# A change to a kernel

A Trainium2 kernel in Tile. Each change is traced through the code before it is run; then its result is given, and at the end why.

## The inputs

The reference program's inputs, by name, type and shape:

~~~text
L0_attn_input_tensor: float32 [8, 512, 256]
L0_attn_ln_gamma: float32 [256]
L0_attn_ln_beta: float32 [256]
L0_attn_W_in: float32 [256, 1160]
L0_attn_b_in: float32 [1160]
L0_attn_A_log: float32 [8]
L0_attn_D_skip: float32 [8]
L0_attn_dt_bias: float32 [8]
L0_attn_W_out: float32 [512, 256]
L0_attn_b_out: float32 [256]
L0_ffn_Wq: float32 [256, 256]
L0_ffn_bq: float32 [256]
L0_ffn_Wk: float32 [256, 256]
L0_ffn_bk: float32 [256]
L0_ffn_Wv: float32 [256, 256]
L0_ffn_bv: float32 [256]
L0_ffn_Wo: float32 [256, 256]
L0_ffn_bo: float32 [256]
L0_ffn_router_w: float32 [256, 1]
L0_ffn_router_b: float32 [1]
L0_ffn_W1: float32 [4, 256, 1024]
L0_ffn_b1: float32 [4, 1024]
L0_ffn_W2: float32 [4, 1024, 256]
L0_ffn_b2: float32 [4, 256]
L0_ffn_ln1_g: float32 [256]
L0_ffn_ln1_b: float32 [256]
L0_ffn_ln2_g: float32 [256]
L0_ffn_ln2_b: float32 [256]
~~~

## The kernel

This version passes the check below. Parts that the changes do not touch are left out, as marked.

~~~python
from contextlib import ExitStack
import concourse.bass as bass
import concourse.tile as tile
from concourse import mybir
from concourse.masks import make_identity, make_upper_triangular, make_lower_triangular
from concourse._compat import with_exitstack
F32 = mybir.dt.float32
FR = mybir.dt.float32r
BF = mybir.dt.bfloat16
I32 = mybir.dt.int32
AF = mybir.ActivationFunctionType
ALU = mybir.AluOpType
AX = mybir.AxisListType
P = 128
DM = 256
KD = DM // P
BATCH = 8
SEQ = 512
NC = SEQ // P
INNER = 512
STATE = 64
MH = 8
MHD = INNER // MH
PROJ = 2 * INNER + 2 * STATE + MH
AH = 16
AD = DM // AH
SLOT = 32
NG = AH * SLOT // P
GH = P // SLOT
NE = 4
DFF = 1024
NF = DFF // P
EPS = 1e-5
R_GAM = 0
R_BET = 2
R_BQ = 4
R_BK = 6
R_BV = 8
R_BIN = 10
R_ALL = 19
@with_exitstack
def mamba_attention_experts(ctx: ExitStack, tc: tile.TileContext, x, ln_g, ln_b, W_in, b_in, A_log, D_skip, dt_bias, W_out,
# ... lines 43 to 45 left out
    PSUM = bass.MemoryType.PSUM
    cp = ctx.enter_context(tc.tile_pool(name="const", bufs=1))
    small = ctx.enter_context(tc.tile_pool(name="small", bufs=3))
    def const(shape, name, dtype=F32, pool=cp):
        return pool.tile(shape, dtype, tag=name, name=name)
# ... lines 51 to 53 left out
    NT = BATCH * NC + NE - 1
    ystack = ExitStack()
    yp = ystack.enter_context(tc.tile_pool(name="ypool", bufs=1, side="right"))
    Y = [const([P, NC, DM + 1], f"y{b}", pool=yp) for b in range(BATCH)]
    KEY = const([P, BATCH * NC], "KEY")
    ROW = const([P, BATCH * NC], "ROW", I32)
    TE, TE1, TE2, TE3 = (const([1, NT], f"TE{i}", I32) for i in range(4))
    drs = ctx.enter_context(tc.tile_pool(name="d_sorted", bufs=1, space=bass.MemoryType.DRAM))
    SX = drs.tile([NT * P, DM + 1], F32, tag="SX", name="SX")
    def Yx(b):
        return Y[b][:, :, 0:DM]
    ident = const([P, P], "ident")
    make_identity(nc, ident)
    mhalf = const([P, NC], "mhalf")
    nc.gpsimd.memset(mhalf, -0.5)
    col = const([P, R_ALL], "col")
    def bcast(vec, n, name, pool=cp):
        t = const([P, n], name, pool=pool)
        nc.scalar.dma_start(out=t, in_=vec.partition_broadcast(P))
        return t
# ... lines 74 to 78 left out
    def over_tiles(t):
        return t[:, None, :].to_broadcast([P, NC, DM])
    def moments(src, tag):
        st = small.tile([P, NC, 6], F32, tag="bn_st", name=f"st_{tag}")
        mv = small.tile([P, NC, 2], F32, tag="bn_mv", name=f"mv_{tag}")
        for c in range(NC):
            nc.vector.bn_stats(st[:, c, :], src[:, c, :])
            nc.vector.bn_aggr(mv[:, c, :], st[:, c, :])
        ve = small.tile([P, NC], F32, tag="bn_ve", name=f"ve_{tag}")
        nc.vector.tensor_scalar(ve, mv[:, :, 1], EPS, None, ALU.add)
        rstd = small.tile([P, NC], F32, tag="bn_rs", name=f"rs_{tag}")
        nc.gpsimd.tensor_tensor(rstd, ve, mhalf, ALU.pow)
        return mv, rstd
    def normalize(dst, src, tag):
        mv, rstd = moments(src, tag)
        for c in range(NC):
            nc.vector.tensor_scalar(dst[:, c, :], src[:, c, :], mv[:, c, 0:1], rstd[:, c : c + 1], ALU.subtract, ALU.mult)
    MV = const([P, BATCH, NC, 2], "MV")
    RS = const([P, BATCH, NC], "RS")
    R2 = const([P, BATCH, NC], "R2")
    DTL = const([P, BATCH * NC, MH], "DTL")
    DLOG = [drs.tile([2, BATCH * NC * MH, P], F32, tag=f"DLOG{i}", name=f"DLOG{i}") for i in range(2)]
    with ExitStack() as p1:
        ew = p1.enter_context(tc.tile_pool(name="a_ew", bufs=1))
        eone = p1.enter_context(tc.tile_pool(name="a_eone", bufs=1))
        etwo = p1.enter_context(tc.tile_pool(name="a_etwo", bufs=2))
        w0 = p1.enter_context(tc.tile_pool(name="a_w0", bufs=1))
        wp = p1.enter_context(tc.tile_pool(name="a_w", bufs=1))
        one = p1.enter_context(tc.tile_pool(name="a_one", bufs=1))
        two = p1.enter_context(tc.tile_pool(name="a_two", bufs=2))
        three = p1.enter_context(tc.tile_pool(name="a_three", bufs=3))
        dr = p1.enter_context(tc.tile_pool(name="a_dram", bufs=2, space=bass.MemoryType.DRAM))
        ps_a = p1.enter_context(tc.tile_pool(name="ps_a", bufs=3, space=PSUM))
        ps_b = p1.enter_context(tc.tile_pool(name="ps_b", bufs=2, space=PSUM))
        ps_v = p1.enter_context(tc.tile_pool(name="ps_v", bufs=1, space=PSUM))
        ps_m = p1.enter_context(tc.tile_pool(name="ps_m", bufs=2, space=PSUM))
        def bank(pool, name):
            return pool.tile([P, 512], F32, tag="bank", name=name)
        def load_x(b):
            t = etwo.tile([P, NC, DM], F32, tag="x", name=f"x{b}")
            nc.sync.dma_start(out=t, in_=xv[b])
            return t
        first_x = load_x(0)
        def raw_weight(w, name):
            raw = etwo.tile([P, KD, DM], F32, tag="raw", name=f"raw_{name}")
            nc.sync.dma_start(out=raw, in_=w.rearrange("(k p) n -> p k n", p=P))
            return raw
        def split_weight(raw, name, scale=1.0, by_head=False):
            hi = const([P, KD, DM], f"{name}_h", FR, pool=ew)
            lo = const([P, KD, DM], f"{name}_l", FR, pool=ew)
# ... lines 129 to 149 left out
        ps = bank(ps_m, "ps_col")
# ... lines 151 to 166 left out
        bvr = etwo.tile([P, KD, P], F32, tag="raw", name="bvr")
        nc.vector.tensor_copy(bvr, col[:, R_BV : R_BV + KD, None].to_broadcast([P, KD, P]))
        ps = bank(ps_m, "ps_bo")
# ... lines 170 to 172 left out
        dtr = etwo.tile([P, KD, P], F32, tag="raw", name="dtr")
        nc.vector.tensor_copy(dtr, col[:, R_BET : R_BET + KD, None].to_broadcast([P, KD, P]))
        ps = bank(ps_m, "ps_dtb")
# ... lines 176 to 184 left out
        SQ = [[const([P, 8, SEQ], f"sq{i}{hf}", BF, pool=wp if i else w0) for hf in range(2)] for i in range(2)]
        SK = [[const([P, 8, SEQ], f"sk{i}{hf}", BF, pool=wp if i else w0) for hf in range(2)] for i in range(2)]
# ... lines 187 to 191 left out
        zrow = etwo.tile([P, DM + 1], F32, tag="raw", name="zrow")
# ... lines 193 to 200 left out
        def prepare(b):
            st = {}
            def norm():
                x = load_x(b) if b else first_x
                bn = small.tile([P, NC, 6], F32, tag="bn_st", name=f"st_x{b}")
# ... lines 206 to 208 left out
                ve = small.tile([P, NC], F32, tag="bn_ve", name=f"ve_x{b}")
                nc.vector.tensor_scalar(ve, MV[:, b, :, 1], EPS, None, ALU.add)
                nc.gpsimd.tensor_tensor(RS[:, b, :], ve, mhalf, ALU.pow)
                v2 = small.tile([P, NC], F32, tag="bn_v2", name=f"v2_{b}")
# ... lines 213 to 218 left out
                st["x"] = [(eone.tile([P, SEQ], FR, tag=f"xh{k}", name=f"xh{b}_{k}"), eone.tile([P, SEQ], FR, tag=f"xl{k}", name=f"xl{b}_{k}"))
                           for k in range(KD)]
                st["D"] = [dr.tile([3, DM, SEQ], BF, tag=f"D{i}", name=f"D{b}_{i}") for i in range(2)]
            def turn(k):
                ps = bank(ps_m, f"ps_t{b}_{k}")
                for c in range(NC):
                    nc.tensor.transpose(ps[:, c * P : (c + 1) * P], Y[b][:, c, k * P : (k + 1) * P], ident)
                hi, lo = st["x"][k]
                nc.scalar.copy(hi, ps)
                nc.vector.tensor_tensor(lo, ps, hi, ALU.subtract)
                if k == KD - 1:
                    nc.gpsimd.tensor_tensor(Yx(b), Yx(b), over_tiles(bo_bc), ALU.add)
            def project(i, hf):
                wh, wl = (Wq2, Wk2)[i]
                ps = bank(ps_m, f"ps_p{b}_{i}_{hf}")
                n = 0
                for k in range(KD):
                    for w, x in ((wh, 0), (wl, 0), (wh, 1)):
                        nc.tensor.matmul(ps, w[:, k, hf * P : (hf + 1) * P], st["x"][k][x], start=n == 0, stop=n == 3 * KD - 1)
                        n += 1
                r = (R_BQ, R_BK)[i] + hf
                parts = etwo.tile([P, 3, SEQ], BF, tag="qp", name=f"qp{b}_{i}_{hf}")
                rest = etwo.tile([P, SEQ], F32, tag="qr", name=f"qr{b}_{i}_{hf}")
                nc.scalar.activation(parts[:, 0, :], ps, AF.Identity, bias=col[:, r : r + 1])
                nc.vector.scalar_tensor_tensor(rest, ps, col[:, r : r + 1], parts[:, 0, :], ALU.add, ALU.subtract)
                nc.scalar.copy(parts[:, 1, :], rest)
                nc.gpsimd.tensor_tensor(parts[:, 2, :], rest, parts[:, 1, :], ALU.subtract)
                nc.sync.dma_start(out=st["D"][i][:, hf * P : (hf + 1) * P, :].rearrange("x p n -> p x n"), in_=parts)
            def values(cc):
                ps = bank(ps_m, f"ps_v{b}_{cc}")
                for c in range(2):
                    cs = slice((2 * cc + c) * P, (2 * cc + c + 1) * P)
                    n = 0
                    for k in range(KD):
                        for x, w in ((0, 0), (0, 1), (1, 0)):
                            nc.tensor.matmul(ps[:, c * DM : (c + 1) * DM], st["x"][k][x][:, cs], Wv2[w][:, k, :], start=n == 0, stop=n == 3 * KD - 1)
                            n += 1
                nc.scalar.copy(Vw[b % 2][:, 2 * cc : 2 * cc + 2, :, 0:AD], ps.rearrange("p (c h e) -> p c h e", c=2, e=AD))
# ... lines 257 to 269 left out
            def spread(i, hf):
                S = (SQ, SK)[i][b % 2][hf]
                D = st["D"][i][:, hf * P : (hf + 1) * P, :].rearrange("x (e h) n -> x e (h n)", e=AD)
                if i:
                    for r, n in ((0, 3), (3, 2), (5, 1)):
                        nc.sync.dma_start(out=S[16 * r : 16 * (r + n), :, :].rearrange("p h n -> p (h n)"), in_=D[0:n])
                else:
                    for r, n, x in ((0, 3, 0), (3, 2, 1), (5, 1, 2)):
                        src = D[x : x + 1].to_broadcast([n, AD, 8 * SEQ]) if n > 1 else D[x]
                        nc.sync.dma_start(out=S[16 * r : 16 * (r + n), :, :].rearrange("p h n -> p (h n)"), in_=src)
            return {"norm": norm, "turn": turn, "project": project, "values": values, "steps": steps, "spread": spread}
        def maxima(b):
            mx = [two.tile([P, NC, 8], F32, tag=f"mx{hf}", name=f"mx{b}_{hf}") for hf in range(2)]
            def unit(n):
                h, c = n // 4, n % 4
                ps = bank(ps_a, f"sa{b}_{n}")
                nc.tensor.matmul(ps, SQ[b % 2][h // 8][0:96, h % 8, c * P : (c + 1) * P], SK[b % 2][h // 8][0:96, h % 8, :],
                                 start=True, stop=True)
                nc.vector.tensor_reduce(mx[h // 8][:, c, h % 8 : h % 8 + 1], ps, AX.X, ALU.max, negate=True)
            def finish(hf):
                mp = two.tile([P, NC, 3, 8], BF, tag="mp", name=f"mp{b}_{hf}")
                rest = two.tile([P, NC, 8], F32, tag="mr", name=f"mr{b}_{hf}")
# ... lines 292 to 295 left out
                ps = ps_m.tile([P, 2, 512], BF, tag="bank", name=f"ps_mx{b}_{hf}")
                for c in range(NC):
                    nc.tensor.transpose(ps[0:24, 0, c * P : (c + 1) * P], mp[:, c, :, :].rearrange("p x h -> p (x h)"), identb)
                mt = two.tile([24, SEQ], BF, tag="mt", name=f"mt{b}_{hf}")
# ... lines 300 to 302 left out
        def outputs(b):
            st = {"N": dr.tile([GH, 2, AD, NG, SEQ], F32, tag="N", name=f"N{b}"), "R": dr.tile([AH, SEQ], F32, tag="R", name=f"R{b}")}
            def scores(g, c):
                ee = three.tile([P, GH, SEQ], F32, tag="ee", name=f"ee{b}_{g}_{c}")
                steps = []
                for j in range(GH):
                    def one_head(j=j):
                        h = 4 * g + j
                        ps = bank(ps_b, f"sb{b}_{g}_{c}_{j}")
                        nc.tensor.matmul(ps, SK[b % 2][h // 8][0:99, h % 8, c * P : (c + 1) * P], SQ[b % 2][h // 8][0:99, h % 8, :],
                                         start=True, stop=True)
                        nc.scalar.activation(ee[:, j, :], ps, AF.Exp)
                    steps.append(one_head)
                return ee, steps
            def av(g, c, ee):
                if c == 0:
                    st["acc"] = bank(ps_v, f"ps_av{b}_{g}")
                acc = st["acc"]
                for j in range(GH):
                    nc.tensor.matmul(acc[j * SLOT : (j + 1) * SLOT, :], Vw[b % 2][:, c, 4 * g + j, :], ee[:, j, :],
                                     start=c == 0, stop=c == NC - 1)
                if c == NC - 1:
                    U = two.tile([P, SEQ], F32, tag="U", name=f"U{b}_{g}")
                    nc.scalar.copy(U, acc)
                    nc.sync.dma_start(out=st["N"].rearrange("j s e g n -> (j s e) g n")[:, g, :], in_=U)
            def divide():
                N, R = st["N"], st["R"]
                st["a"] = one.tile([P, KD, SEQ], F32, tag="at", name=f"at{b}")
                for s in range(2):
                    nc.sync.dma_start(out=st["a"][64 * s : 64 * s + 64, :, :], in_=N[:, 0, :, 2 * s : 2 * s + 2, :])
                den = two.tile([P, 64], F32, tag="den", name=f"den{b}")
                nc.sync.dma_start(out=den, in_=N[:, 1, 0, :, :].rearrange("j g (x n) -> j g x n", x=8))
                nc.vector.reciprocal(den, den)
                nc.sync.dma_start(out=R.rearrange("h (x n) -> (h x) n", x=8), in_=den)
                rb = one.tile([P, KD, SEQ], F32, tag="rb", name=f"rb{b}")
                for s in range(2):
                    for j in range(GH):
                        nc.sync.dma_start(out=rb[64 * s + 16 * j : 64 * s + 16 * j + 16, :, :],
                                          in_=R[4 * j + 2 * s : 4 * j + 2 * s + 2, :].partition_broadcast(16))
                for k in range(KD):
                    nc.gpsimd.tensor_tensor(st["a"][:, k, :], st["a"][:, k, :], rb[:, k, :], ALU.mult)
            def out_proj(cc):
                ps = bank(ps_m, f"ps_wo{b}_{cc}")
                for c in range(2):
                    cs = slice((2 * cc + c) * P, (2 * cc + c + 1) * P)
                    for k in range(KD):
                        nc.tensor.matmul(ps[:, c * DM : (c + 1) * DM], st["a"][:, k, cs], Wo_sb[:, k, :], start=k == 0, stop=k == KD - 1)
                y = Yx(b)[:, 2 * cc : 2 * cc + 2, :]
                nc.vector.tensor_tensor(y, y, ps.rearrange("p (c d) -> p c d", c=2), ALU.add)
            def norm():
                normalize(Yx(b), Yx(b), f"a{b}")
                nc.gpsimd.tensor_tensor(Yx(b), Yx(b), over_tiles(g1_bc), ALU.mult)
                nc.gpsimd.tensor_tensor(Yx(b), Yx(b), over_tiles(b1_bc), ALU.add)
                prod = one.tile([P, DM], F32, tag="prod", name=f"prod{b}")
                for c in range(NC):
                    nc.vector.scalar_tensor_tensor(prod, Yx(b)[:, c, :], 1.0, rw_bc, ALU.mult, ALU.mult,
                                                   accum_out=KEY[:, b * NC + c : b * NC + c + 1])
            return {"scores": scores, "av": av, "divide": divide, "out_proj": out_proj, "norm": norm}
        def decays():
            TM = BATCH * NC * MH
            nc.scalar.activation(A_bc, A_bc, AF.Exp)
            nc.vector.tensor_scalar(A_bc, A_bc, -1.0, None, ALU.mult)
            triU = etwo.tile([P, P], F32, tag="raw", name="triU")
            make_upper_triangular(nc, triU, val=1.0, diag=True)
            nc.gpsimd.memset(triU[0:64, 64:128], 0.0)
            xd = DTL.rearrange("p t h -> p (t h)")
            pair = [etwo.tile([P, NC, TM], F32, tag="x", name=f"decay{i}") for i in range(2)]
            n, e, u, d = (pair[0][:, i, :] for i in range(4))
            m, ln, a = (pair[1][:, i, :] for i in range(3))
            nc.vector.scalar_tensor_tensor(n, xd, -1.0, xd, ALU.mult, ALU.min)
            nc.scalar.activation(e, n, AF.Exp)
            nc.vector.tensor_scalar(u, e, 1.0, None, ALU.add)
# ... lines 375 to 381 left out
            nc.vector.tensor_tensor(ln, ln, e, ALU.mult)
            nc.vector.scalar_tensor_tensor(u, xd, 0.0, ln, ALU.max, ALU.add)
            nc.vector.tensor_tensor(a.rearrange("p (t h) -> p t h", h=MH), u.rearrange("p (t h) -> p t h", h=MH),
                                    A_bc[:, None, :].to_broadcast([P, BATCH * NC, MH]), ALU.mult)
            nc.vector.tensor_scalar(u, u, 1e-38, None, ALU.max)
            nc.scalar.activation(ln, u, AF.Ln)
            parts = [etwo.tile([P, 2, 2, P], FR, tag="qp", name=f"dpart{i}") for i in range(2)]
            for g in range(2):
                gs = slice(g * P, (g + 1) * P)
                ps = bank(ps_m, f"ps_d{g}")
                nc.tensor.matmul(ps[:, 0:P], a[:, gs], triU, start=True, stop=True)
                nc.tensor.transpose(ps[:, P : 2 * P], ln[:, gs], ident)
                own = etwo.tile([P, 2, P], F32, tag="qr", name=f"own{g}")
                nc.vector.tensor_copy(own[:, 0, :], ps[:, 0:P])
                nc.vector.tensor_tensor(own[:, 1, :], ps[:, P : 2 * P], own[:, 0, :], ALU.subtract)
                for i in range(2):
                    nc.scalar.copy(parts[i][:, 0, g, :], own[:, i, :])
                    nc.vector.tensor_tensor(parts[i][:, 1, g, :], own[:, i, :], parts[i][:, 0, g, :], ALU.subtract)
            for i in range(2):
                for x in range(2):
                    nc.sync.dma_start(out=DLOG[i][x].rearrange("(g r) t -> r g t", g=2), in_=parts[i][:, x, :, :].bitcast(F32))
        made = {}
        def part(make, b):
            if (make, b) not in made:
                made[make, b] = make(b)
            return made[make, b]
        NGR = BATCH * NG
        LAG = 3
        todo = {}
        def at(s, f, *args):
            todo.setdefault(max(s, -LAG), []).append(lambda: f(*args))
        for b in range(BATCH):
            s0 = NG * b
            p, o = ({n: (lambda *a, m=m, b=b, n=n: part(m, b)[n](*a)) for n in names} for m, names in (
                (prepare, ("norm", "turn", "project", "values", "steps", "spread")), (outputs, ("divide", "out_proj", "norm"))))
            at(s0 - 8, p["norm"])
            at(s0 - 7, p["turn"], 0)
            at(s0 - 7, p["turn"], 1)
            at(s0 - 7, p["project"], 0, 0)
            at(s0 - 7, p["project"], 1, 0)
            at(s0 - 6, p["spread"], 0, 0)
            at(s0 - 6, p["spread"], 1, 0)
            at(s0 - 6, p["project"], 0, 1)
            at(s0 - 6, p["project"], 1, 1)
            at(s0 - 3, p["values"], 0)
            at(s0 - 4, p["spread"], 0, 1)
# ... lines 428 to 456 left out
    with ExitStack() as pr:
        rp = pr.enter_context(tc.tile_pool(name="route", bufs=1, side="right", reuse_waits="tile"))
        ps_r = pr.enter_context(tc.tile_pool(name="ps_r", bufs=1, space=PSUM, side="right", reuse_waits="tile"))
        N = BATCH * NC
        def rt(shape, name, dtype=F32):
            return const(shape, f"r_{name}", dtype, pool=rp)
# ... lines 463 to 467 left out
        nc.vector.tensor_tensor(up, kf, key, ALU.is_gt)
        nc.vector.tensor_tensor(kf, kf, up, ALU.subtract)
        nc.vector.tensor_copy(ki, kf)
        nc.vector.tensor_scalar(ki, ki, NE - 1, None, ALU.bitwise_and)
# ... lines 472 to 475 left out
        below = rt([P, P], "below")
        make_upper_triangular(nc, below, val=1.0, diag=False)
        ones = rt([P, P], "ones")
        nc.gpsimd.memset(ones, 1.0)
        ps = ps_r.tile([P, 2 * P], F32, tag="rank", name="ps_rank")
        flat = oh.rearrange("p e t -> p (e t)")
        nc.tensor.matmul(ps[:, 0:P], below, flat, start=True, stop=True)
        nc.tensor.matmul(ps[:, P : 2 * P], ones, flat, start=True, stop=True)
        count = rt([P, NE, N], "count")
        nc.vector.tensor_copy(count, ps[:, P : 2 * P].rearrange("p (e t) -> p e t", e=NE))
# ... lines 486 to 500 left out
        row = rt([P, NE, N], "row")
        nc.vector.tensor_tensor(row, cur, count, ALU.subtract)
        nc.vector.tensor_tensor(row, row, ps[:, 0:P].rearrange("p (e t) -> p e t", e=NE), ALU.add)
        nc.vector.scalar_tensor_tensor(row, base[:, 0:NE, None].to_broadcast([P, NE, N]), float(P), row, ALU.mult, ALU.add)
        nc.vector.tensor_tensor(row, row, oh, ALU.mult)
        rowf = rt([P, N], "rowf")
# ... lines 507 to 509 left out
        it, te, ge = rt([1, NT], "it"), rt([1, NT], "te"), rt([1, NT], "ge")
        nc.gpsimd.iota(TE, pattern=[[1, NT]], base=0, channel_multiplier=0)
        nc.vector.tensor_copy(it, TE)
        nc.vector.tensor_scalar(te, it, base[0:1, 1:2], None, ALU.is_ge)
# ... lines 514 to 520 left out
        for b in range(BATCH):
            for c in range(NC):
                t = b * NC + c
                nc.gpsimd.indirect_dma_start(out=SX[:, :], out_offset=bass.IndirectOffsetOnAxis(ap=ROW[:, t : t + 1], axis=0),
                                             in_=Y[b][:, c, :], in_offset=None)
    ystack.close()
    with ExitStack() as p1:
        def sb(name, bufs):
            return p1.enter_context(tc.tile_pool(name=name, bufs=bufs, reuse_waits="tile"))
        def psum(name, bufs):
            return p1.enter_context(tc.tile_pool(name=name, bufs=bufs, space=PSUM, reuse_waits="tile"))
        ew, one, etwo, wp, two, three, five = (sb("b_ew", 1), sb("b_one", 1), sb("b_etwo", 2), sb("b_w", 1), sb("b_two", 2), sb("b_three", 3),
                                               sb("b_five", 5))
        ps_mm, ps_e, ps_g, ps_y, ps_s = psum("ps_mm", 3), psum("ps_e", 2), psum("ps_g", 1), psum("ps_y", 1), psum("ps_s", 1)
        def bank(pool, name):
            return pool.tile([P, 512], F32, tag="bank", name=name)
        NW = PROJ - MH
        NTL = NW // P
        raw = const([P, KD, NW], "W_raw", pool=one)
        nc.sync.dma_start(out=raw, in_=W_in.rearrange("(k p) n -> p k n", p=P)[:, :, 0:NW])
        W_out_sb = const([P, INNER // P, DM], "W_out_sb", pool=wp)
        nc.sync.dma_start(out=W_out_sb, in_=W_out.rearrange("(k p) n -> p k n", p=P))
        ob_bc = bcast(b_out, DM, "ob_bc", wp)
        l2_bc = bcast(ln2_b, DM, "l2_bc", one)
        nc.vector.tensor_tensor(ob_bc, ob_bc, l2_bc, ALU.add)
        Wh, Wl = (const([P, KD, NW], f"W_in_{s}", FR, pool=ew) for s in "hl")
        for k in range(KD):
            g = col[:, R_GAM + k : R_GAM + k + 1]
            nc.scalar.activation(Wh[:, k, :], raw[:, k, :], AF.Copy, scale=g)
            nc.vector.scalar_tensor_tensor(Wl[:, k, :], raw[:, k, :], g, Wh[:, k, :], ALU.mult, ALU.subtract)
        ps = bank(ps_mm, "ps_bias")
        for t in range(NTL):
            for k in range(KD):
                nc.tensor.matmul(ps[:, t : t + 1], raw[:, k, t * P : (t + 1) * P], col[:, R_BET + k : R_BET + k + 1],
                                 start=k == 0, stop=k == KD - 1)
        bias = const([P, NTL], "bias", pool=wp)
        nc.vector.tensor_tensor(bias, ps[:, 0:NTL], col[:, R_BIN : R_BIN + NTL], ALU.add)
        TN = BATCH * NC
        mean, r1 = MV.rearrange("p b c t -> p (b c) t")[:, :, 0], RS.rearrange("p b c -> p (b c)")
        r12, s1, s2 = (const([P, TN], s, pool=wp) for s in ("r12", "s1", "s2"))
        nc.vector.tensor_tensor(r12, r1, R2.rearrange("p b c -> p (b c)"), ALU.mult)
        nc.vector.tensor_scalar(s1, r1, 1.0, None, ALU.add)
        nc.vector.tensor_tensor(s2, r1, mean, ALU.mult)
        KE = 82
        neg = const([64, 64], "neg", pool=one)
        make_lower_triangular(nc, neg, val=-1e30, diag=False)
        d16 = const([P, MH], "d16", pool=one)
        nc.vector.tensor_tensor(d16, ident[:, 64:72], ident[:, 72:80], ALU.add)
        ER = [const([P, MH, 64], f"ER{i}", FR, pool=wp) for i in range(6)]
        sel = const([P, 1], "sel", pool=one)
        nc.vector.tensor_tensor(sel, ident[:, 80:81], ident[:, 81:82], ALU.add)
        LE = [const([P, NC, 2, P], f"LE{i}", FR, pool=wp) for i in range(2)]
        SL = [const([P, NC, 2, STATE], f"SL{i}", pool=wp) for i in range(2)]
        for t in ER:
            nc.vector.tensor_copy(t[64:128], d16[64:128, :, None].to_broadcast([64, MH, 64]))
            nc.vector.tensor_copy(t[0:64], neg[:, None, :].to_broadcast([64, MH, 64]))
        for t in LE:
            nc.vector.tensor_copy(t.rearrange("p c u s -> p (c u s)"), sel.to_broadcast([P, NC * 2 * P]))
            for c in range(NC):
                nc.vector.tensor_copy(t[0:64, c, 0, 0:64], ident[0:64, 0:64])
                nc.vector.tensor_copy(t[0:64, c, 1, 64:128], ident[0:64, 0:64])
        for t in SL:
            for c in range(NC):
                nc.gpsimd.tensor_copy(t[64:128, c, 0, :], ident[64:128, 64:128])
                nc.gpsimd.tensor_copy(t[0:64, c, 1, :], ident[0:64, 0:64])
        D_bc = bcast(D_skip, MH, "D_bc", one)
        dcol = const([P, 4], "dcol", pool=wp)
        for u in range(2):
            nc.vector.tensor_copy(dcol[64 * u : 64 * u + 64, :], D_bc[64 * u : 64 * u + 64, u::2])
        st = {b: {} for b in range(BATCH)}
        def load(b):
            s = st[b]
            xt = etwo.tile([P, NC, DM], F32, tag="x", name=f"x{b}")
            nc.sync.dma_start(out=xt, in_=xv[b])
            s["xh"] = xt
            s["xr"] = etwo.tile([P, NC, DM], F32, tag="xr", name=f"xr{b}")
            for c in range(NC):
                t = b * NC + c
                nc.vector.tensor_scalar(s["xr"][:, c, :], xt[:, c, :], s1[:, t : t + 1], s2[:, t : t + 1], ALU.mult, ALU.subtract)
                nc.vector.tensor_scalar(xt[:, c, :], xt[:, c, :], mean[:, t : t + 1], r12[:, t : t + 1], ALU.subtract, ALU.mult)
            nc.gpsimd.tensor_tensor(s["xr"], s["xr"], over_tiles(ob_bc), ALU.add)
            src = DLOG[1].rearrange("x (t h) s -> x h t s", h=MH)[:, :, b * NC : (b + 1) * NC, :]
            for x in range(2):
                for u in range(2):
                    us = slice(64 * u, 64 * u + 64)
                    nc.sync.dma_start(out=LE[b % 2][64 + 8 * x : 72 + 8 * x, :, u, us].bitcast(F32), in_=src[x, :, :, us])
        def turn(b, k):
            s = st[b]
            ps = bank(ps_mm, f"ps_u{b}_{k}")
            for c in range(NC):
                nc.tensor.transpose(ps[:, c * P : (c + 1) * P], s["xh"][:, c, k * P : (k + 1) * P], ident)
            hi, lo = (one.tile([P, SEQ], FR, tag=f"u{i}{k}", name=f"u{i}{k}_{b}") for i in "hl")
            nc.scalar.copy(hi, ps)
            nc.vector.tensor_tensor(lo, ps, hi, ALU.subtract)
            s["u", k] = hi, lo
        def project(b, t):
            s = st[b]
            ps = bank(ps_mm, f"ps_p{b}_{t}")
            i = 0
            for k in range(KD):
                hi, lo = s["u", k]
                for w, u in ((Wh, hi), (Wl, hi), (Wh, lo)):
                    nc.tensor.matmul(ps, w[:, k, t * P : (t + 1) * P], u, start=i == 0, stop=i == 3 * KD - 1)
                    i += 1
            bc = bias[:, t : t + 1]
            if t < 4:
                if t == 0:
                    s["z"] = etwo.tile([P, 4, SEQ], F32, tag="z", name=f"z{b}")
                nc.scalar.activation(s["z"][:, t, :], ps, AF.Identity, bias=bc)
            elif t < 8:
                if t == 4:
                    s["xs"] = etwo.tile([P, 4, SEQ], F32, tag="xs", name=f"xs{b}")
                nc.scalar.activation(s["xs"][:, t - 4, :], ps, AF.Identity, bias=bc)
            else:
                s["B"], s["C"] = (etwo.tile([STATE, SEQ], F32, tag=f"t{i}", name=f"t{i}_{b}") for i in "BC")
                nc.scalar.activation(s["B"], ps[0:64, :], AF.Identity, bias=bc[0:64])
                nc.scalar.activation(s["C"], ps[64:128, :], AF.Identity, bias=bc[64:128])
        def gate(b):
            z = st[b]["z"].rearrange("p j n -> p (j n)")
            nc.scalar.activation(z, z, AF.Silu)
        def btok(b):
            ps = bank(ps_mm, f"ps_bt{b}")
            for c in range(NC):
                nc.tensor.transpose(ps[:, c * STATE : (c + 1) * STATE], st[b]["B"][:, c * P : (c + 1) * P], ident[0:64, 0:64])
            v = ps[:, 0 : NC * STATE].rearrange("p (c n) -> p c n", n=STATE)
            nc.scalar.copy(SL[b % 2][0:64, :, 0, :], v[0:64])
            nc.scalar.copy(SL[b % 2][64:128, :, 1, :], v[64:128])
        def xtok(b, c):
            s = st[b]
            ps = bank(ps_mm, f"ps_xt{b}_{c}")
            for j in range(4):
                nc.tensor.transpose(ps[:, j * P : (j + 1) * P], s["xs"][:, j, c * P : (c + 1) * P], ident)
            for u in range(2):
                us = slice(64 * u, 64 * u + 64)
                t = s["XH", 2 * c + u] = five.tile([P, INNER], F32, tag="XH", name=f"XH{b}_{c}_{u}")
                nc.scalar.copy(t[us, :], ps[us, :])
            s["xd", c] = two.tile([P, 4, P], F32, tag="xd", name=f"xd{b}_{c}")
            nc.gpsimd.tensor_tensor(s["xd", c], s["xs"][:, :, c * P : (c + 1) * P],
                                    dcol[:, :, None].to_broadcast([P, 4, P]), ALU.mult)
        cnt = [0]
        def decay(b, i):
            s = st[b]
            c, u = i // 2, i % 2
            er = ER[cnt[0] % 6]
            cnt[0] += 1
            t = b * NC + c
            nc.sync.dma_start(out=er[80:82].bitcast(F32), in_=DLOG[0][:, t * MH : (t + 1) * MH, 64 * u : 64 * u + 64])
            ps = bank(ps_e, f"ps_e{b}_{i}")
            nc.tensor.matmul(ps, LE[b % 2][0:KE, c, u, :], er[0:KE].rearrange("p h t -> p (h t)"), start=True, stop=True)
            ed = s["ed", i] = three.tile([P, MH, 64], F32, tag="ed", name=f"ed{b}_{i}")
            nc.scalar.activation(ed.rearrange("p h t -> p (h t)"), ps, AF.Exp)
            if u == 0:
                s["g"] = ps_g.tile([P, 2, 64], F32, tag="g", name=f"ps_g{b}_{c}")
            ts = slice(c * P + 64 * u, c * P + 64 * u + 64)
            for v in range(2):
                w = s["B"][:, ts] if v == u else ident[0:64, 0:64]
                nc.tensor.matmul(s["g"][64 * v : 64 * v + 64, u, :], w, s["C"][:, ts], start=True, stop=True)
            mm = s["m", i] = three.tile([P, MH, 64], F32, tag="m", name=f"m{b}_{i}")
            nc.vector.tensor_tensor(mm, ed, s["g"][:, u, None, :].to_broadcast([P, MH, 64]), ALU.mult)
        def step(b, i):
            s = st[b]
            c, u = i // 2, i % 2
            ks = slice(0, 128) if i else slice(0, 64)
            xh, mm, ed = s["XH", i], s["m", i], s["ed", i]
            if i < 2 * NC - 1:
                xw = two.tile([P, INNER], F32, tag="xw", name=f"xw{b}_{i}")
                nc.vector.tensor_tensor(xw[ks].rearrange("p (h e) -> p h e", e=MHD), xh[ks].rearrange("p (h e) -> p h e", e=MHD),
                                        ed[ks, :, 63:64].to_broadcast([ks.stop, MH, MHD]), ALU.mult)
                ps = ps_s.tile([P, 256], F32, tag="s", name=f"ps_s{b}_{i}")
                for v in range(2):
                    nc.tensor.matmul(ps[64 * v : 64 * v + 64, :], SL[b % 2][ks, c, u, :], xw[ks, 256 * v : 256 * v + 256],
                                     start=True, stop=True)
                nx = s["XH", i + 1]
                hs = slice(64 * u, 64 * u + 64)
                nc.scalar.copy(nx[hs, 0:256], ps[0:64, :])
                nc.vector.tensor_copy(nx[hs, 256:512], ps[64:128, :])
            if u == 0:
                s["y"] = ps_y.tile([P, 4, P], F32, tag="y", name=f"ps_y{b}_{c}")
            for h in range(MH):
                v = h % 2
                nc.tensor.matmul(s["y"][64 * v : 64 * v + 64, h // 2, 64 * u : 64 * u + 64], xh[ks, h * MHD : (h + 1) * MHD],
                                 mm[ks, h, :], start=True, stop=True)
        def outproj(b, c):
            s = st[b]
            y = two.tile([P, 4, P], F32, tag="y", name=f"y{b}_{c}")
            nc.vector.tensor_tensor(y, s["y"], s["xd", c], ALU.add)
            nc.gpsimd.tensor_tensor(y, y, s["z"][:, :, c * P : (c + 1) * P], ALU.mult)
            if c % 2 == 0:
                s["o"] = bank(ps_mm, f"ps_o{b}_{c}")
            o = s["o"][:, (c % 2) * DM : (c % 2 + 1) * DM]
            for k in range(4):
                nc.tensor.matmul(o, y[:, k, :], W_out_sb[:, k, :], start=k == 0, stop=k == 3)
            if c % 2:
                xr = s["xr"][:, c - 1 : c + 1, :]
                nc.vector.tensor_tensor(xr, xr, s["o"].rearrange("p (c d) -> p c d", c=2), ALU.add)
                nc.sync.dma_start(out=ov[b, :, c - 1 : c + 1, :], in_=xr)
        def prep(b):
            ops = [lambda: load(b), lambda: turn(b, 0), lambda: turn(b, 1), lambda: project(b, 8), lambda: btok(b)]
            ops += [lambda t=t: project(b, t) for t in range(4)] + [lambda: gate(b)]
            ops += [lambda t=t: project(b, t) for t in range(4, 8)]
            return ops
        for f in prep(0):
            f()
        for b in range(BATCH):
            nxt = prep(b + 1) if b + 1 < BATCH else []
            xtok(b, 0)
            decay(b, 0)
            for i in range(2 * NC):
                if i % 2 == 0 and i // 2 + 1 < NC:
# ... lines 730 to 737 left out
    with ExitStack() as p2:
        def sb(name, bufs, **kw):
            return p2.enter_context(tc.tile_pool(name=name, bufs=bufs, reuse_waits="tile", **kw))
        wp1, raws, wp1r, wp = sb("e_w1", 1), sb("e_raw", 2), sb("e_w1r", 1, side="right"), sb("e_w", 1)
        two, three, four = sb("e_two", 2), sb("e_three", 3), sb("e_four", 4)
        ps_h, ps_y, ps_t = (sb(n, b, space=PSUM) for n, b in (("ps_h", 4), ("ps_y2", 2), ("ps_t", 2)))
        def bank(pool, name):
            return pool.tile([P, 512], F32, tag="bank", name=name)
        def split_weights(name, view, rows, hi_pool, lo_pool):
            hi = const([P, NE, DFF * KD], f"{name}_h", FR, pool=hi_pool)
            lo = const([P, NE, DFF * KD], f"{name}_l", FR, pool=lo_pool)
            for e in range(NE):
                for i in range(2):
                    raw = raws.tile([P, DFF], F32, tag="raw", name=f"{name}_raw{e}_{i}")
                    r = rows // 2
                    nc.sync.dma_start(out=raw.rearrange("p (k n) -> p k n", k=r), in_=view[e][:, i * r : (i + 1) * r, :])
                    for j in range(2):
                        u, v = slice(512 * j, 512 * (j + 1)), slice(DFF * i + 512 * j, DFF * i + 512 * (j + 1))
                        nc.scalar.copy(hi[:, e, v], raw[:, u])
                        nc.vector.tensor_tensor(lo[:, e, v], raw[:, u], hi[:, e, v], ALU.subtract)
            return [t.rearrange("p e n -> p (e n)") for t in (hi, lo)]
        b1_bc = const([P, NE * DFF], "b1_bc", pool=wp)
        nc.scalar.dma_start(out=b1_bc, in_=b1.rearrange("e n -> (e n)").partition_broadcast(P))
        b2_bc = const([P, NE * DM], "b2_bc", pool=wp)
        nc.scalar.dma_start(out=b2_bc, in_=b2.rearrange("e n -> (e n)").partition_broadcast(P))
        W1s = split_weights("W1", W1.rearrange("e (k p) n -> e p k n", p=P), KD, wp1, wp1r)
        W2s = split_weights("W2", W2.rearrange("e (f p) n -> e p f n", p=P), NF, wp, wp)
        def load(t):
            xs = four.tile([P, DM + 1], F32, tag="xs", name=f"xs{t}")
            nc.sync.dma_start(out=xs, in_=SX[t * P : (t + 1) * P, :])
            ps = bank(ps_t, f"ps_x{t}")
            for k in range(KD):
                nc.tensor.transpose(ps[:, k * P : (k + 1) * P], xs[:, k * P : (k + 1) * P], ident)
            xh = two.tile([P, DM], FR, tag="xh", name=f"xh{t}")
            xl = two.tile([P, DM], FR, tag="xl", name=f"xl{t}")
            nc.scalar.copy(xh, ps[:, 0:DM])
            nc.vector.tensor_tensor(xl, ps[:, 0:DM], xh, ALU.subtract)
            return xs, xh, xl
        def first(t, xs, xh, xl):
            off = nc.tensor.value_load(TE3[0:1, t : t + 1], min_val=0, max_val=(NE - 1) * DFF * KD)
            boff = nc.vector.value_load(TE1[0:1, t : t + 1], min_val=0, max_val=(NE - 1) * DFF)
            h = two.tile([P, DFF], F32, tag="h", name=f"h{t}")
            for n in range(2):
                ps = bank(ps_h, f"ps_h{t}_{n}")
                i = 0
                for k in range(KD):
# ... lines 784 to 789 left out
        def turn(t, h):
            hh = three.tile([P, DFF], FR, tag="hh", name=f"hh{t}")
            hl = three.tile([P, DFF], FR, tag="hl", name=f"hl{t}")
            for n in range(2):
                ps = bank(ps_t, f"ps_ht{t}_{n}")
                for j in range(4):
                    f = 4 * n + j
                    nc.tensor.transpose(ps[:, j * P : (j + 1) * P], h[:, f * P : (f + 1) * P], ident)
                s = slice(n * 512, (n + 1) * 512)
                nc.scalar.activation(hh[:, s], ps, AF.Relu)
                nc.vector.scalar_tensor_tensor(hl[:, s], ps, 0.0, hh[:, s], ALU.max, ALU.subtract)
            return hh, hl
        def second(t, xs, hh, hl, off):
            goff = nc.gpsimd.value_load(TE2[0:1, t : t + 1], min_val=0, max_val=(NE - 1) * DM)
            nc.gpsimd.tensor_tensor(xs[:, 0:DM], xs[:, 0:DM], b2_bc[:, bass.ds(goff, DM)], ALU.add)
            ps = bank(ps_y, f"ps_y{t}")
            i = 0
            for f in range(NF):
                for x, w in ((hh, 0), (hh, 1), (hl, 0)):
                    nc.tensor.matmul(ps[:, 0:DM], x[:, f * P : (f + 1) * P], W2s[w][:, bass.ds(off + f * DM, DM)],
                                     start=i == 0, stop=i == 3 * NF - 1)
                    i += 1
            y = two.tile([P, DM], F32, tag="y", name=f"y{t}")
            nc.vector.tensor_tensor(y, ps[:, 0:DM], xs[:, 0:DM], ALU.add)
            st = small.tile([P, 6], F32, tag="e_st", name=f"st_e{t}")
            mv = small.tile([P, 2], F32, tag="e_mv", name=f"mv_e{t}")
            nc.vector.bn_stats(st, y)
            nc.vector.bn_aggr(mv, st)
            ve = small.tile([P, 1], F32, tag="e_ve", name=f"ve_e{t}")
            nc.vector.tensor_scalar(ve, mv[:, 1:2], EPS, None, ALU.add)
            rs = small.tile([P, 1], F32, tag="e_rs", name=f"rs_e{t}")
            nc.gpsimd.tensor_tensor(rs, ve, mhalf[:, 0:1], ALU.pow)
            nc.vector.tensor_scalar(y, y, mv[:, 0:1], rs, ALU.subtract, ALU.mult)
            nc.gpsimd.tensor_tensor(y, y, g2_bc, ALU.mult)
            nc.gpsimd.indirect_dma_start(out=orow, out_offset=bass.IndirectOffsetOnAxis(ap=xs[:, DM : DM + 1].bitcast(I32), axis=0),
                                         in_=y, in_offset=None, bounds_check=BATCH * SEQ - 1, oob_is_err=False, compute_op=ALU.add)
        xs, xp, hs, off, hp = {}, {}, {}, {}, {}
        def stage1(t):
            if t < NT:
                xs[t], *xp[t] = load(t)
                hs[t], off[t] = first(t, xs[t], *xp[t])
        stage1(0)
        stage1(1)
        hp[0] = turn(0, hs[0])
        for t in range(NT):
            stage1(t + 2)
            if t + 1 < NT:
                hp[t + 1] = turn(t + 1, hs[t + 1])
            second(t, xs[t], *hp[t], off[t])
_INS = ["L0_attn_input_tensor", "L0_attn_ln_gamma", "L0_attn_ln_beta", "L0_attn_W_in", "L0_attn_b_in", "L0_attn_A_log",
        "L0_attn_D_skip", "L0_attn_dt_bias", "L0_attn_W_out", "L0_attn_b_out", "L0_ffn_Wq", "L0_ffn_bq", "L0_ffn_Wk",
        "L0_ffn_bk", "L0_ffn_Wv", "L0_ffn_bv", "L0_ffn_Wo", "L0_ffn_bo", "L0_ffn_router_w", "L0_ffn_router_b", "L0_ffn_W1",
        "L0_ffn_b1", "L0_ffn_W2", "L0_ffn_b2", "L0_ffn_ln1_g", "L0_ffn_ln1_b", "L0_ffn_ln2_g", "L0_ffn_ln2_b"]
_OUTS = [((BATCH, SEQ, DM), "float32")]
def kernel(**inputs):
    import numpy as _np
    import concourse.bacc as _bacc
    from concourse.bass_utils import run_bass_kernel_spmd as _run
    nc = _bacc.Bacc("TRN2", target_bir_lowering=False, num_devices=1)
    arrays, args = {}, []
    for name in _INS:
        a = _np.ascontiguousarray(inputs[name])
        arrays[f"in_{name}_dram"] = a
        args.append(nc.dram_tensor(f"in_{name}_dram", a.shape, mybir.dt.from_np(a.dtype), kind="ExternalInput").ap())
    for i, (shape, dtype) in enumerate(_OUTS):
        dt = mybir.dt.from_np(_np.dtype(dtype))
        args.append(nc.dram_tensor(f"out_{i}_dram", shape, dt, kind="ExternalOutput").ap())
    with tile.TileContext(nc, schedule_with_timeline_sim=True) as tc:
        mamba_attention_experts(tc, *args)
    r = _run(nc, [arrays], core_ids=[0])
# ... lines 860 to 862 left out
~~~

## The check

Each version is built for the chip and then run in the instruction-level simulator with its race detector on. The run must end, and the outputs must be finite and agree with the reference within bounds. A version can fail by a data race, a semaphore race, a deadlock, NaN or inf, wrong values, a read of memory that it has not written, or a refusal by the build. The simulator fills memory that was never written with NaN and refuses most reads of bytes that still belong to an earlier tile. Tile gives a tile its slot at its first write; tiles of one tag take their slots in the order in which the code first writes them, while other ready work may be reordered; a deadlock over slots is found when the kernel is built. The race detector takes semaphore waits and drains, with what follows from them, as order. Queue order serves between TensorE's matmuls and transposes, except in the row-tile case below; on another engine it does not order a compute instruction's write after an earlier compute instruction's read, whatever the distance. It also counts as data races, when nothing orders them, two engines on one PSUM bank and 32-partition quadrant, reads included; two matmuls from different row tiles of one tiling mode into one bank and quadrant; and two Pool instructions in which different Q7 cores both read or both write the same 16 partitions, the cores being counted from each operand's start partition. A wait on an engine's compute instruction covers its earlier compute instructions. Most reads of SBUF or PSUM bytes last written under another tensor's name are refused, padding included.

## Change 1, to the kernel above

~~~diff
--- before.py
+++ after.py
@@ -538,8 +538,9 @@
         NTL = NW // P
         raw = const([P, KD, NW], "W_raw", pool=one)
         nc.sync.dma_start(out=raw, in_=W_in.rearrange("(k p) n -> p k n", p=P)[:, :, 0:NW])
-        W_out_sb = const([P, INNER // P, DM], "W_out_sb", pool=wp)
-        nc.sync.dma_start(out=W_out_sb, in_=W_out.rearrange("(k p) n -> p k n", p=P))
+        Wo_raw = const([P, INNER // P, DM], "Wo_raw", pool=one)
+        nc.sync.dma_start(out=Wo_raw, in_=W_out.rearrange("(k p) n -> p k n", p=P))
+        Woh, Wol = (const([P, INNER // P, DM], f"W_out_{s}", FR, pool=wp) for s in "hl")
         ob_bc = bcast(b_out, DM, "ob_bc", wp)
         l2_bc = bcast(ln2_b, DM, "l2_bc", one)
         nc.vector.tensor_tensor(ob_bc, ob_bc, l2_bc, ALU.add)
@@ -555,6 +556,21 @@
                                  start=k == 0, stop=k == KD - 1)
         bias = const([P, NTL], "bias", pool=wp)
         nc.vector.tensor_tensor(bias, ps[:, 0:NTL], col[:, R_BIN : R_BIN + NTL], ALU.add)
+        nc.vector.tensor_scalar(bias[:, 0:4], bias[:, 0:4], 0.5, None, ALU.mult)
+        for k in range(0, 4, 2):
+            nc.scalar.copy(Woh[:, k : k + 2, :], Wo_raw[:, k : k + 2, :])
+            nc.vector.tensor_tensor(Wol[:, k : k + 2, :], Wo_raw[:, k : k + 2, :], Woh[:, k : k + 2, :], ALU.subtract)
+        bcol = const([P, 4, 2], "bcol", FR, pool=one)
+        nc.vector.tensor_copy(bcol[:, :, 0], bias[:, 4:8])
+        nc.vector.tensor_tensor(bcol[:, :, 1], bias[:, 4:8], bcol[:, :, 0], ALU.subtract)
+        brow = const([2, INNER], "brow", FR, pool=wp)
+        ones2 = const([2, P], "ones2", FR, pool=wp)
+        nc.vector.tensor_copy(ones2, mhalf[0:2, 0:1].to_broadcast([2, P]))
+        nc.vector.tensor_scalar(ones2, ones2, -2.0, None, ALU.mult)
+        ps = bank(ps_mm, "ps_brow")
+        for j in range(4):
+            nc.tensor.transpose(ps[0:2, j * P : (j + 1) * P], bcol[:, j, :].bitcast(F32), ident)
+        nc.vector.tensor_copy(brow, ps[0:2, :])
         TN = BATCH * NC
         mean, r1 = MV.rearrange("p b c t -> p (b c) t")[:, :, 0], RS.rearrange("p b c -> p (b c)")
         r12, s1, s2 = (const([P, TN], s, pool=wp) for s in ("r12", "s1", "s2"))
@@ -584,9 +600,11 @@
                 nc.gpsimd.tensor_copy(t[64:128, c, 0, :], ident[64:128, 64:128])
                 nc.gpsimd.tensor_copy(t[0:64, c, 1, :], ident[0:64, 0:64])
         D_bc = bcast(D_skip, MH, "D_bc", one)
-        dcol = const([P, 4], "dcol", pool=wp)
+        DI = const([P, MH, 64], "DI", pool=wp)
         for u in range(2):
-            nc.vector.tensor_copy(dcol[64 * u : 64 * u + 64, :], D_bc[64 * u : 64 * u + 64, u::2])
+            us = slice(64 * u, 64 * u + 64)
+            for h in range(MH):
+                nc.vector.tensor_scalar(DI[us, h, :], ident[us, us], D_bc[us, h : h + 1], None, ALU.mult)
         st = {b: {} for b in range(BATCH)}
         def load(b):
             s = st[b]
@@ -626,18 +644,16 @@
             if t < 4:
                 if t == 0:
                     s["z"] = etwo.tile([P, 4, SEQ], F32, tag="z", name=f"z{b}")
-                nc.scalar.activation(s["z"][:, t, :], ps, AF.Identity, bias=bc)
-            elif t < 8:
-                if t == 4:
-                    s["xs"] = etwo.tile([P, 4, SEQ], F32, tag="xs", name=f"xs{b}")
-                nc.scalar.activation(s["xs"][:, t - 4, :], ps, AF.Identity, bias=bc)
+                nc.scalar.activation(s["z"][:, t, :], ps, AF.Identity, bias=bc, scale=0.5)
             else:
                 s["B"], s["C"] = (etwo.tile([STATE, SEQ], F32, tag=f"t{i}", name=f"t{i}_{b}") for i in "BC")
                 nc.scalar.activation(s["B"], ps[0:64, :], AF.Identity, bias=bc[0:64])
                 nc.scalar.activation(s["C"], ps[64:128, :], AF.Identity, bias=bc[64:128])
         def gate(b):
             z = st[b]["z"].rearrange("p j n -> p (j n)")
-            nc.scalar.activation(z, z, AF.Silu)
+            th = one.tile([P, 4 * SEQ], F32, tag="th", name=f"th{b}")
+            nc.scalar.activation(th, z, AF.Tanh)
+            nc.vector.scalar_tensor_tensor(z, th, 1.0, z, ALU.add, ALU.mult)
         def btok(b):
             ps = bank(ps_mm, f"ps_bt{b}")
             for c in range(NC):
@@ -648,15 +664,17 @@
         def xtok(b, c):
             s = st[b]
             ps = bank(ps_mm, f"ps_xt{b}_{c}")
-            for j in range(4):
-                nc.tensor.transpose(ps[:, j * P : (j + 1) * P], s["xs"][:, j, c * P : (c + 1) * P], ident)
+            nc.tensor.matmul(ps, ones2, brow, start=True, stop=False)
+            i = 0
+            for k in range(KD):
+                hi, lo = s["u", k]
+                for u, w in ((hi, Wh), (hi, Wl), (lo, Wh)):
+                    nc.tensor.matmul(ps, u[:, c * P : (c + 1) * P], w[:, k, INNER : 2 * INNER], start=False, stop=i == 3 * KD - 1)
+                    i += 1
             for u in range(2):
                 us = slice(64 * u, 64 * u + 64)
                 t = s["XH", 2 * c + u] = five.tile([P, INNER], F32, tag="XH", name=f"XH{b}_{c}_{u}")
                 nc.scalar.copy(t[us, :], ps[us, :])
-            s["xd", c] = two.tile([P, 4, P], F32, tag="xd", name=f"xd{b}_{c}")
-            nc.gpsimd.tensor_tensor(s["xd", c], s["xs"][:, :, c * P : (c + 1) * P],
-                                    dcol[:, :, None].to_broadcast([P, 4, P]), ALU.mult)
         cnt = [0]
         def decay(b, i):
             s = st[b]
@@ -677,6 +695,8 @@
                 nc.tensor.matmul(s["g"][64 * v : 64 * v + 64, u, :], w, s["C"][:, ts], start=True, stop=True)
             mm = s["m", i] = three.tile([P, MH, 64], F32, tag="m", name=f"m{b}_{i}")
             nc.vector.tensor_tensor(mm, ed, s["g"][:, u, None, :].to_broadcast([P, MH, 64]), ALU.mult)
+            us = slice(64 * u, 64 * u + 64)
+            nc.gpsimd.tensor_tensor(mm[us], mm[us], DI[us], ALU.add)
         def step(b, i):
             s = st[b]
             c, u = i // 2, i % 2
@@ -703,13 +723,18 @@
         def outproj(b, c):
             s = st[b]
             y = two.tile([P, 4, P], F32, tag="y", name=f"y{b}_{c}")
-            nc.vector.tensor_tensor(y, s["y"], s["xd", c], ALU.add)
-            nc.gpsimd.tensor_tensor(y, y, s["z"][:, :, c * P : (c + 1) * P], ALU.mult)
+            nc.vector.tensor_tensor(y, s["y"], s["z"][:, :, c * P : (c + 1) * P], ALU.mult)
+            yh, yl = (two.tile([P, 4, P], FR, tag=f"y{i}", name=f"y{i}{b}_{c}") for i in "hl")
+            nc.scalar.copy(yh, y)
+            nc.gpsimd.tensor_tensor(yl, y, yh, ALU.subtract)
             if c % 2 == 0:
                 s["o"] = bank(ps_mm, f"ps_o{b}_{c}")
             o = s["o"][:, (c % 2) * DM : (c % 2 + 1) * DM]
+            i = 0
             for k in range(4):
-                nc.tensor.matmul(o, y[:, k, :], W_out_sb[:, k, :], start=k == 0, stop=k == 3)
+                for t, w in ((yh, Woh), (yh, Wol), (yl, Woh)):
+                    nc.tensor.matmul(o, t[:, k, :], w[:, k, :], start=i == 0, stop=i == 11)
+                    i += 1
             if c % 2:
                 xr = s["xr"][:, c - 1 : c + 1, :]
                 nc.vector.tensor_tensor(xr, xr, s["o"].rearrange("p (c d) -> p c d", c=2), ALU.add)
@@ -717,7 +742,6 @@
         def prep(b):
             ops = [lambda: load(b), lambda: turn(b, 0), lambda: turn(b, 1), lambda: project(b, 8), lambda: btok(b)]
             ops += [lambda t=t: project(b, t) for t in range(4)] + [lambda: gate(b)]
-            ops += [lambda t=t: project(b, t) for t in range(4, 8)]
             return ops
         for f in prep(0):
             f()
~~~

### Trace

1. The diff, in order.
 - Weights: `W_out_sb` becomes `Wo_raw` in `one` plus `Woh`, `Wol` in `wp`.
 - Setup: columns 0:4 of `bias` are halved. New are `bcol`, `brow`, `ones2` and a `ps_brow` tile of `ps_mm` tag "bank".
 - `dcol` becomes `DI` [128, 8, 64].
 - `project` loses the `xs` branch, and `z` is scaled by 0.5.
 - `gate` uses Tanh and a `one` tile `th`.
 - `xtok` no longer transposes `xs`. It runs 13 matmuls into its "bank" tile and reads `s["u", k]`, `Wh`, `Wl`. `xd` goes.
 - `decay` adds `DI` into `mm[us]` on Pool.
 - `outproj` multiplies PSUM by `z`, splits `y` into tags `yh`, `yl`, and runs 12 matmuls per output.
 - `prep` drops the four projects t = 4..7, so 14 ops become 10.

2. Output weight split. `for k in range(0, 4, 2)` covers k = 0:2 and 2:4, all of `Woh` and `Wol`. `Wo_raw` is filled by its DMA under its own name. The products are hi·hi, hi·lo and lo·hi, with start at i = 0 and stop at i = 11, so each group has one start. The two groups in `s["o"]` run one after another on disjoint columns 0:256 and 256:512. The second start clears bits but not data, as the Trainium skill's PSUM page says, and the first group is already complete. Nothing is wrong here.

3. Are the bias row and ones correct? `mhalf` is -0.5, and times -2.0 gives 1.0 in `ones2`. `bcol[:, j, :]` is [128, 2], and its transpose is [2, 128] into `ps[0:2, j*128:...]`. Four of them fill 512 columns, and `brow` copies all of them on partitions 0:2. The contraction of `ones2` with `brow` has K = 2 and gives hi + lo of bias columns 4:8 for every token. The halving touches only columns 0:4. The values agree.

4. Gate values. `z` holds 0.5·ps + 0.5·bias = v/2. Then (tanh(v/2) + 1)·v/2 equals silu(v). The in-place `z` has identical input and output positions. `th` has all 2048 columns written before it is read. This holds.

5. Skip term. `DI[us, h, :]` is `ident[us, us]` times D[h], both inputs and the output starting at partition 64u. For i = 0, `ks` is 0:64 and `us` is 0:64. For i = 3, u = 1, tokens are in rows 64:128 of `XH` and the state is in 0:64, so D·x lands on the token rows. For i = 7 the same. `mm` is written whole by VectorE, then updated by Pool, then read by the step, each an edge Tile tracks. GpSimd sees only SBUF operands. No fault in this term.

6. `outproj` operands. `nc.vector.tensor_tensor(y, s["y"], z, mult)` takes one PSUM input, which is legal. The Pool subtraction reads `y` and `yh` from SBUF. Full-width tiles keep the Q7 cores on their own partitions.

7. Space. The larger tiles of the b pools, in bytes per partition: W_raw 9216, Wo_raw 4096, Woh and Wol 8192, Wh and Wl 18432, ER 12288, LE 8192, SL 4096, x and xr 16384, z 16384, B and C 8192, u 8192, th 8192, XH 10240, ed and m 12288, xw 4096, y tags 12288, DI 2048, brow and ones2 2560, ob and l2 2048. They come to 167424, well short of about 208 KiB even with some tens of KiB of constants. Space is not the concern.

8. New lifetime of `u`. `turn` writes `hi, lo = (one.tile([P, SEQ], FR, tag=f"u{i}{k}", ...))` in `one`, which is `sb("b_one", 1)`: one slot for each of the four tags. Before, the last reader of batch b's `u` was `project(b, 7)`, the last op of `prep(b)`, which precedes the loop trips of batch b. Now `xtok(b, c)` reads `u[:, c * P : (c + 1) * P]` for c = 0..3, and those calls belong to batch b's own loop. Can `turn(b + 1, k)` get the slot in time?

9. First batch by hand. `prep(0)` writes `uh0_0` and its three companions. `nxt = prep(1)` is built, and `xtok(0, 0)` reads `u` of batch 0. In the loop, the visible condition `if i % 2 == 0 and i // 2 + 1 < NC` holds for i = 0, 2, 4, which fits `xtok(0, 1)`, `xtok(0, 2)`, `xtok(0, 3)`. The body and the pacing of `nxt` (730 to 737) are left out. The 10 ops start load, turn 0, turn 1, project 8, btok. With the former 14 ops spread over 8 trips at about two a trip, trip 0 holds load and turn 0, trip 1 turn 1 and project 8, all ahead of trip 4.

10. Consequence under that pacing. `nc.scalar.copy(hi, ps)` of `turn(1, 0)` is the first write of the new `uh0`. Its slot is released only after every accessor of the batch 0 tile, `xtok(0, 3)` among them. Could the scheduler simply run `xtok(0, 3)` first, as ready work? Its output tile `ps_xt0_3` has tag "bank" of `ps_mm`, and tiles of one tag are first written in code order. Ahead of it stand `ps_u1_0`, `ps_u1_1` and `ps_p1_8`. The transposes fill the first two banks, but their release needs the blocked copies. `ps_p1_8` is first written by a matmul that reads the new `hi`, which does not exist yet. So `ps_xt0_3` cannot be first written before `ps_p1_8`.

11. The cycle: copy into `uh0_1` → release of `uh0_0` → `xtok(0, 3)` → order of tag "bank" → first matmul of `project(1, 8)` → copy into `uh0_1`. Three banks in `ps_mm` do not help, since the first-write order itself blocks. The cycle opens only if every `nxt` op from project 8 on is held back behind `xtok(0, 3)` in trip 4. That would leave most of the original 14 ops to the last trips, which is possible but unlikely.

12. Weighing. Arithmetic, operands and space hold. The stretched lifetime of the single-buffered `u` tiles is the one serious fault. It would be met while the kernel is built, before any value is computed, so it ranks first. The forecast is a deadlock over slots, subject to the unseen pacing lines.

Verdict before the run: it deadlocks (chance of passing: 13 in 100).

### Result

The version deadlocked.

~~~text
DeadlockException: Deadlock detected!
Tile xr2_7116 (needed by I-7117, InstTensorScalarPtr from kernel.py::617) is waiting for a slot of tag 'xr' of pool 'b_etwo' (bufs=2); all of that tag's slots are held by xr0_6552, xr1_6701.
Tile uh0_1_6720 (needed by I-6722, InstTensorCopy from kernel.py::631) is waiting for a slot of tag 'uh0' of pool 'b_one' (bufs=1); all of that tag's slots are held by uh0_0_6571.
Tile uh1_1_6774 (needed by I-6776, InstTensorCopy from kernel.py::631) is waiting for a slot of tag 'uh1' of pool 'b_one' (bufs=1); all of that tag's slots are held by uh1_0_6580.
Tile x4_7944 (needed by I-7945, InstDMACopy from kernel.py::612) is waiting for a slot of tag 'x' of pool 'b_etwo' (bufs=2); all of that tag's slots are held by x2_7114, x3_7529.
Tile ed0_7_7002 (needed by I-7003, InstActivation from kernel.py::689) is waiting for a slot of tag 'ed' of pool 'b_three' (bufs=3); all of that tag's slots are held by ed0_4_6846, ed0_5_6920, ed0_6_6957.
Tile ps_e1_1_7089 (needed by I-7090, InstMatmult from kernel.py::687) is waiting for a slot of tag 'bank' of pool 'ps_e' (bufs=2); all of that tag's slots are held by ps_e0_7_7000, ps_e1_0_7066.
If the tiles on a line above must be live at the same time, raise bufs= for their tag or give some of them another tag.
  line 881, in kernel: with tile.TileContext(nc, schedule_with_timeline_sim=True) as tc:
~~~

## Trying a fix

Steps 8 to 11 found this fault: uh0_1_6720 and uh1_1_6774, needed by the line-631 copies, wait on the single b_one slots of uh0_0_6571 and uh1_0_6580. The xr, x, ed and ps_e lines are likely consequences. Two slots per u tag are needed.

~~~diff
--- before.py
+++ after.py
@@ -628,5 +628,5 @@
             for c in range(NC):
                 nc.tensor.transpose(ps[:, c * P : (c + 1) * P], s["xh"][:, c, k * P : (k + 1) * P], ident)
-            hi, lo = (one.tile([P, SEQ], FR, tag=f"u{i}{k}", name=f"u{i}{k}_{b}") for i in "hl")
+            hi, lo = (etwo.tile([P, SEQ], FR, tag=f"u{i}{k}", name=f"u{i}{k}_{b}") for i in "hl")
             nc.scalar.copy(hi, ps)
             nc.vector.tensor_tensor(lo, ps, hi, ALU.subtract)
~~~

With `etwo`, `turn(b + 1, k)` writes beside batch b's tiles and waits only for readers of batch b - 1, all earlier in the code. Four tags of 2048 bytes add 8192, taking step 7's total to 175616 bytes per partition, below about 208 KiB before constants. The build stopped before any values or races were checked, so the half-partition Pool addition of `DI` and the unseen pacing remain risks; a pass is likely. Chance of passing: 77 in 100.

The patched version passed the check.

The run confirms that a second slot for each `u` tag ends the deadlock and that no other fault remains for the check; the patched version was not run on a chip. It does not show which `xtok` closed the cycle: steps 9 to 11 guess at left-out lines. "Two slots per u tag are needed" is too strong: holding `project(1, 8)` and the ops after it behind `xtok(0, 3)`, the order that step 11 names, could also open the cycle. The cure keeps the change and costs 8192 bytes per partition.

## Why change 1 failed

The rule, from the check's text and the message, is that a tile gets its slot at its first write, that this write waits for the release of an earlier tile when all slots of the tag are held, and that tiles of one tag are first written in code order. Before the change `xtok` read `s["xs"]`, in `etwo`, and every reader of a batch's `u` stood inside `prep(b)`, ahead of that batch's loop, so one slot was enough.

On a chip. The build stops while the instructions are being ordered, so no program exists and nothing reaches a chip.

The trace in hindsight. The verdict of a deadlock was right. Step 8 decided it, with steps 10 and 11 giving the likely chain. Step 1 is false: "It runs 13 matmuls into its "bank" tile". With KD = 2 there is 1 bias matmul plus 2·3 = 6, so 7. Steps 9 to 11 rested on a guess about the left-out pacing; the message settles that doubt for the `u` tiles, but `xtok(0, 3)` is likely not the first reader blocked. Under step 9's own pacing `project(1, 8)` stands in trip 1, and `xtok(0, 2)` likely in trip 2, so steps 10 and 11 passed over an earlier reader of the same `u`. The message's `ed` line, with `ed0_4` still held, fits a block there, since `step(0, 4)` reads the tokens that `xtok(0, 2)` writes. The patched version, differing only in the pool of `u`, settles for the check the doubts on space, the bias row, the gate and the `DI` term.

To carry over. When a change gives a tile a later last reader, check whether a later tile that needs its slot is first written earlier in the code than that reader. If all slots of the tag are then held, the reader must not itself wait on that write, whether through data or through the first-write order of another tag.
